# Double-buffering the second expert matmul's PSUM output for the later routing groups by reusing the scan's y bank

A Trainium2 kernel in raw Bass, reviewed for correctness before it was run.

## The reference

~~~python
import numpy as np
import jax
import jax.numpy as jnp
def _softmax(x, axis=-1):
    return jax.nn.softmax(x, axis=axis)
def _gelu(x):
    return jax.nn.gelu(x, approximate=True)
def _silu(x):
    return jax.nn.silu(x)
def _sigmoid(x):
    return jax.nn.sigmoid(x)
def _layernorm(x, axis=-1, eps=1e-05):
    m = jnp.mean(x, axis=axis, keepdims=True)
    v = jnp.var(x, axis=axis, keepdims=True)
    return (x - m) / jnp.sqrt(v + eps)
def _scatter_add(tgt, idx, src, axis=0):
    return tgt.at[idx].add(src)
def _segment_sum(src, seg, n):
    return jax.ops.segment_sum(src, seg, n)
kernel_name = 'mk_sandwich_d1_jaxref_r8_4c7486'
def setup_inputs(seed: int=0):
    np.random.seed(seed)
    _w = jnp.asarray
    def _L0_attn_setup():
        import jax, jax.numpy as jnp
        import numpy as np
        Bsz, L, D, N = (2, 256, 128, 16)
        LN_EPS = 1e-05
        key = jax.random.key(seed)
        ks = jax.random.split(key, 5)
        A_log = -jnp.broadcast_to(jnp.log(jnp.arange(1, N + 1, dtype=jnp.float32))[None, :], (D, N))
        return {'x': jax.random.normal(ks[0], (Bsz, L, D), jnp.float32), 'W_dt': jax.random.normal(ks[1], (D, D), jnp.float32) * 0.02, 'b_dt': jnp.zeros((D,), jnp.float32), 'W_B': jax.random.normal(ks[2], (N, D), jnp.float32) * 0.02, 'W_C': jax.random.normal(ks[3], (N, D), jnp.float32) * 0.02, 'D_param': jnp.ones((D,), jnp.float32), 'A_log': A_log, 'gamma': jnp.ones((D,), jnp.float32), 'beta': jnp.zeros((D,), jnp.float32)}
    _L0_attn_in = _L0_attn_setup()
    def _L0_ffn_setup():
        import jax, jax.numpy as jnp
        import numpy as np
        B, S, D, H, E = (2, 256, 128, 512, 8)
        TOP_K = 2
        key = jax.random.key(seed)
        ks = jax.random.split(key, 5)
        scale = 0.02
        return {'x': jax.random.normal(ks[0], (B, S, D), dtype=jnp.float32), 'gate_w': jax.random.normal(ks[1], (D, E), dtype=jnp.float32) * scale, 'gate_b': jnp.zeros((E,), dtype=jnp.float32), 'w1': jax.random.normal(ks[2], (E, D, H), dtype=jnp.float32) * scale, 'b1': jnp.zeros((E, H), dtype=jnp.float32), 'w2': jax.random.normal(ks[3], (E, H, D), dtype=jnp.float32) * scale, 'b2': jnp.zeros((E, D), dtype=jnp.float32)}
    _L0_ffn_in = _L0_ffn_setup()
    _d = {'L0_attn_x': _L0_attn_in['x'], 'L0_attn_W_dt': _L0_attn_in['W_dt'], 'L0_attn_b_dt': _L0_attn_in['b_dt'], 'L0_attn_W_B': _L0_attn_in['W_B'], 'L0_attn_W_C': _L0_attn_in['W_C'], 'L0_attn_D_param': _L0_attn_in['D_param'], 'L0_attn_A_log': _L0_attn_in['A_log'], 'L0_attn_gamma': _L0_attn_in['gamma'], 'L0_attn_beta': _L0_attn_in['beta'], 'L0_ffn_gate_w': _L0_ffn_in['gate_w'], 'L0_ffn_gate_b': _L0_ffn_in['gate_b'], 'L0_ffn_w1': _L0_ffn_in['w1'], 'L0_ffn_b1': _L0_ffn_in['b1'], 'L0_ffn_w2': _L0_ffn_in['w2'], 'L0_ffn_b2': _L0_ffn_in['b2']}
    _x0 = _d['L0_attn_x']
    _d['L0_attn_x'] = jax.random.normal(jax.random.fold_in(jax.random.key(seed), 1), (8, 512, 128), dtype=_x0.dtype)
    del _x0
    return _d
def reference(L0_attn_x, L0_attn_W_dt, L0_attn_b_dt, L0_attn_W_B, L0_attn_W_C, L0_attn_D_param, L0_attn_A_log, L0_attn_gamma, L0_attn_beta, L0_ffn_gate_w, L0_ffn_gate_b, L0_ffn_w1, L0_ffn_b1, L0_ffn_w2, L0_ffn_b2):
    def _L0_attn_ref(x, W_dt, b_dt, W_B, W_C, D_param, A_log, gamma, beta):
        import jax, jax.numpy as jnp
        import numpy as np
        Bsz, L, D, N = (2, 256, 128, 16)
        LN_EPS = 1e-05
        residual = x
        mu = jnp.mean(x, axis=-1, keepdims=True)
        var = jnp.var(x, axis=-1, keepdims=True)
        xn = (x - mu) * jax.lax.rsqrt(var + LN_EPS) * gamma + beta
        dt = jax.nn.softplus(xn @ W_dt.T + b_dt)
        A = -jnp.exp(A_log)
        B_in = xn @ W_B.T
        C_in = xn @ W_C.T
        A_bar = jnp.exp(dt[..., None] * A)
        Bx = dt[..., None] * B_in[:, :, None, :] * xn[..., None]
        def step(h, inputs):
            a_t, bx_t, c_t = inputs
            h = a_t * h + bx_t
            y_t = jnp.einsum('bn,bdn->bd', c_t, h)
            return (h, y_t)
        h0 = jnp.zeros((x.shape[0], D, N), x.dtype)
        _, ys = jax.lax.scan(step, h0, (jnp.transpose(A_bar, (1, 0, 2, 3)), jnp.transpose(Bx, (1, 0, 2, 3)), jnp.transpose(C_in, (1, 0, 2))))
        y = jnp.transpose(ys, (1, 0, 2)) + D_param * residual
        return y
    def _L0_ffn_ref(x, gate_w, gate_b, w1, b1, w2, b2):
        import jax, jax.numpy as jnp
        import numpy as np
        B, S, D, H, E = (2, 256, 128, 512, 8)
        TOP_K = 2
        gate_logits = jnp.einsum('bsd,de->bse', x, gate_w) + gate_b
        gate_weights = jax.nn.softmax(gate_logits, axis=-1)
        topk_values, topk_indices = jax.lax.top_k(gate_weights, TOP_K)
        hidden = jax.nn.relu(jnp.einsum('bsd,edh->bseh', x, w1) + b1)
        expert_out = jnp.einsum('bseh,ehd->bsed', hidden, w2) + b2
        sel = jnp.take_along_axis(expert_out, topk_indices[..., None], axis=2)
        return jnp.sum(topk_values[..., None] * sel, axis=2)
    x = L0_attn_x
    x = x + _layernorm(_L0_attn_ref(_layernorm(x, axis=-1), L0_attn_W_dt, L0_attn_b_dt, L0_attn_W_B, L0_attn_W_C, L0_attn_D_param, L0_attn_A_log, L0_attn_gamma, L0_attn_beta), axis=-1)
    x = x + _layernorm(_L0_ffn_ref(_layernorm(x, axis=-1), L0_ffn_gate_w, L0_ffn_gate_b, L0_ffn_w1, L0_ffn_b1, L0_ffn_w2, L0_ffn_b2), axis=-1)
    return x
_drawn_inputs = setup_inputs
def setup_inputs(seed=0):
    import zlib
    import numpy as np
    out = dict(_drawn_inputs(seed))
    spreads = {'L0_attn_b_dt': (0.0, 0.1),
     'L0_attn_D_param': (1.0, 0.2),
     'L0_attn_gamma': (1.0, 0.2),
     'L0_attn_beta': (0.0, 0.1),
     'L0_ffn_gate_b': (0.0, 0.1),
     'L0_ffn_b1': (0.0, 0.1),
     'L0_ffn_b2': (0.0, 0.1)}
    factors = {}
    for name, (base, spread) in spreads.items():
        noise = np.random.default_rng([zlib.crc32(name.encode()), seed]).standard_normal(out[name].shape)
        drawn = base * np.exp(spread * noise) if base else spread * noise
        out[name] = jnp.asarray(drawn.astype(out[name].dtype))
    for name, factor in factors.items():
        out[name] = (out[name] * factor).astype(out[name].dtype)
    return out
~~~

## The kernel before

This version passed the check below.

Parts that the change does not touch are left out, as marked.

~~~python
from contextlib import ExitStack
import concourse.bass as bass
from concourse import mybir
F32 = mybir.dt.float32
F32R = mybir.dt.float32r
BF16 = mybir.dt.bfloat16
I32 = mybir.dt.int32
U32 = mybir.dt.uint32
ALU = mybir.AluOpType
ACT = mybir.ActivationFunctionType
AX = mybir.AxisListType
P = 128
EPS = 1e-5
SEQS, T, D, N = 8, 512, 128, 16
E, HID, TOPK = 8, 512, 2
K = T // P
HC = HID // P
PAIRS = N // 2
CHUNK = 4
NC = N // CHUNK
GROUPS = (2, 2, 2, 2)
KM = K * max(GROUPS)
GROUP_OF = [g for g, n in enumerate(GROUPS) for _ in range(n)]
FIRST = [sum(GROUPS[:g]) for g in range(len(GROUPS))]
LAST = [sum(GROUPS[:g + 1]) - 1 for g in range(len(GROUPS))]
TILES = [n * K * TOPK + E - 1 for n in GROUPS]
TILE0 = [sum(TILES[:g]) for g in range(len(GROUPS) + 1)]
ALL_TILES = TILE0[-1]
SENT = len(GROUPS) - 1
SENT_ROWS = GROUPS[SENT] * T
NOWHERE = 1e6
TM = max(TILES)
SETS = 2
NX2 = 4
NW = 5
BATCH = 4
NB = 2
NMIX = 2
NYG = 2
NH = 3
NCH = 2
NA = 5
NU = 2
NBR = 4
NLATE = NU + 1
NHID = 2
NHT = 3
OUTS = 2
NO = 3
WCOLS = HID + HC
TOP_LINKS, SECOND_LINKS, START_LINKS, SLOT_LINKS = 8, 6, 9, 4
def cut(size):
    return [(g, TILE0[g] + j, min(size, n - j)) for g, n in enumerate(TILES) for j in range(0, n, size)]
LOADS = cut(BATCH)
STORES = cut(OUTS)
LOAD_OF = {q + j: m for m, (_, q, n) in enumerate(LOADS) for j in range(n)}
FIRST_SENT = min(m for m, (g, _, _) in enumerate(LOADS) if g == SENT)
SENT_STORES = [m for m, (g, _, _) in enumerate(STORES) if g == SENT]
STORE_OF = {q + j: m for m, (_, q, n) in enumerate(STORES) for j in range(n)}
END = SEQS * PAIRS
COST = {
    "stats": 1.3, "shift_all": 0.3, "gx": 0.72, "drive": 0.62, "scan": 1.16, "y_stats": 1.3, "x1": 2.45, "y_shift": 0.2,
    "gate_bias": 0.45, "softmax": 2.0, "second": 2.05, "starts": 2.4, "slots": 1.8, "mix": 3.6,
    "mix_shift": 0.4,
    "scales_all": 0.9, "norm": 1.6, "norm_u": 1.6, "skip_copy": 0.6, "channels": 0.7, "rows": 0.62, "spread": 0.4, "softplus": 2.7,
    "decay": 0.65, "y_scale": 0.6, "x1_scale": 1.4, "x2": 1.6, "gate_copy": 0.6, "gate_exp": 1.2, "weigh_copy": 0.5,
    "mix_scale": 0.6, "result": 1.6, "tile_copy": 0.6, "tile_relu": 1.12, "tile_keep": 0.4,
    "turn": 0.46, "turn_u": 0.46, "states": 0.9, "delta": 0.9, "reduce": 0.9, "gate_turn": 0.46, "gate_logits": 0.9,
    "count": 0.5, "weigh_turn": 0.46, "bias_mix": 0.9, "tile_turn": 0.46, "tile_pick": 0.05, "tile_up": 0.94, "tile_down": 0.94,
    "dt_add": 1.3, "norm_first": 0.9, "delta_first": 0.5, "dt_first": 0.65, "weigh": 2.4, "scatter": 1.27, "gather": 1.27, "add": 0.7,
    "weights_2": 0.4, "clear": 0.4, "rows_out": 0.4, "b_spread": 0.4, "tile_weights": 0.7, "tile_load": 0.4, "tile_store": 0.4,
    "tile_send": 1.27, "yg_load": 0.8, "tile_ids": 0.2, "id_shift": 0.2, "id_set": 0.3,
    "store": 0.4,
}
LANDING = 2.4
MOVES = {"weights_2": 7.2, "clear": 4.0, "rows_out": 0.15, "spread": 2.65, "b_spread": 1.4, "tile_weights": 0.85, "tile_load": 1.0,
         "store": 0.5, "scatter": 0.3, "gather": 0.3, "tile_store": 0.5, "tile_send": 0.3, "yg_load": 1.0}
HOP = 0.18
URGENCY = {
    "weights_2": 19.5, "clear": 5, "stats": 25, "scales_all": 4, "shift_all": 13, "norm": 25.5, "norm_first": 11.5,
    "turn": 21.5, "channels": 12, "states": 10, "rows": 12, "rows_out": 0, "delta": 5.5, "delta_first": 21.5,
    "softplus": 3, "gx": 7.5, "norm_u": 16.5, "turn_u": 25, "skip_copy": 22.5, "spread": 14.5, "b_spread": 9.5,
    "drive": 23.5, "decay": 5.5, "scan": 20.5, "weigh": 16, "reduce": 26.5, "y_stats": 13, "y_scale": 18, "x1": 5.5,
    "x1_scale": 25, "y_shift": 6.5, "x2": 13.5, "gate_turn": 22, "gate_copy": 1, "gate_logits": 3.5, "gate_bias": 14,
    "gate_exp": 13.5, "softmax": 8, "second": 20.5, "count": 9, "starts": 14.5, "slots": 6.5, "scatter": 15.5,
    "id_shift": 14.5, "id_set": 28, "tile_ids": 7, "tile_load": 27, "tile_turn": 26.5, "tile_copy": 28,
    "tile_weights": 12.5, "tile_pick": 7, "tile_up": 45.5, "tile_relu": 36, "tile_down": 12, "tile_keep": 4,
    "tile_send": 0, "tile_store": 12.5, "weigh_turn": 33, "weigh_copy": 22.5, "yg_load": 29.5, "gather": 22.5,
    "bias_mix": 23.5, "mix": 25, "mix_scale": 20.5, "mix_shift": 7, "result": 26, "add": 0, "store": 2.5, "dt_add": 7.5,
    "dt_first": 5,
}
WARM, WARM_UP, HEAD_WARM, TURN_WARM = 0.26, 16.0, 14, 2
BUSY_UNTIL = {"DVE": 6.1, "ACT": 6.4, "PE": 7.0, "POOL": 2.7, "SP": 8.5}
PAIR_READS = ("gx", "softmax", "second", "starts", "slots", "y_shift")
POOL_READS = ("weigh", "dt_add")
ROW_DMA, ROW_GAP = ("scatter", "gather", "tile_send"), 1.3
ON = {
    "DVE": "norm_first dt_first stats shift_all gx drive scan y_stats x1 gate_bias softmax second starts slots y_shift mix mix_shift add tile_ids id_shift",
    "ACT": "id_set scales_all norm norm_u skip_copy channels rows softplus decay y_scale x1_scale x2 gate_copy gate_exp weigh_copy "
           "mix_scale result tile_copy tile_relu tile_keep",
    "PE": "turn turn_u states delta delta_first reduce gate_turn gate_logits count weigh_turn bias_mix tile_turn tile_pick tile_up tile_down",
    "POOL": "dt_add weigh scatter gather tile_send",
    "SP": "weights_2 clear rows_out b_spread spread tile_weights tile_load tile_store yg_load store",
}
ENGINE = {kind: engine for engine, kinds in ON.items() for kind in kinds.split()}
def tasks(alone):
    todo = {}
    def at(kind, i, part, *after):
        todo[kind, i, part] = (URGENCY[kind], [a for a in after if a in todo or a[1] >= 0])
    def scan_of(n):
        return ("scan", n, 1)
    def dt_of(b):
        return ("dt_add" if b else "dt_first", b, 0)
    def before(n, h, far):
        return (2 * n + h - far) // 2, (2 * n + h - far) % 2
    at("weights_2", 0, 0, scan_of(2 * PAIRS), *(("clear", i, 0) for i in range(SETS)))
    for i in range(SETS):
        at("clear", i, 0, scan_of(4 + 4 * i))
    for b in range(1, SEQS):
        at("stats", b, 0)
    at("scales_all", 0, 0, *(("stats", b, 0) for b in range(1, SEQS)))
    at("shift_all", 0, 0, ("scales_all", 0, 0))
    for b in range(SEQS):
        n0 = PAIRS * b
        due = scan_of(n0 - PAIRS)
        if b:
            at("norm", b, 0, ("shift_all", 0, 0), due)
        else:
            at("norm_first", 0, 0)
        at("turn", b, 0, ("norm" if b else "norm_first", b, 0))
        at("channels", b, 0, ("turn", b, 0), ("gx", b - 2, 0))
        at("states", b, 0, ("channels", b, 0))
        at("rows", b, 0, ("states", b, 0), ("rows_out", b - 2, 0))
        at("rows_out", b, 0, ("rows", b, 0), ("b_spread", n0 - PAIRS - 1, 0), ("spread", b - 2, NC - 1))
        if b:
            at("delta", b, 0, ("rows", b, 0))
        else:
            at("delta_first", 0, 0, ("states", 0, 0))
        at("softplus", b, 0, ("delta" if b else "delta_first", b, 0), *([dt_of(b - 1)] if b else []))
        at(*dt_of(b), ("softplus", b, 0), ("decay", n0 - PAIRS - 1, 1))
        at("gx", b, 0, dt_of(b), ("drive", n0 - 1, 1))
# ... lines 142 to 163 left out
        at("gate_exp", b, 0, ("gate_bias", b, 0))
    at("y_shift", 0, 0, ("x1", SEQS - 1, 0))
    for g in range(len(GROUPS)):
        at("softmax", g, 0, *(("gate_exp", b, 0) for b in range(FIRST[g], LAST[g] + 1)))
# ... lines 168 to 171 left out
        for b in range(FIRST[g], LAST[g] + 1):
            for r in range(TOPK * K):
                at("scatter", b, r, ("slots", g, 0), ("clear", g % SETS, 0),
                   *([("id_shift" if r >= K else "id_set", b, 0)] if g == SENT else []),
                   *(("tile_load", m, 0) for m, (gg, _, _) in enumerate(LOADS) if gg == g - SETS))
            if g == SENT:
                at("id_set", b, 0, *(("scatter", b - NX2, r) for r in range(TOPK * K)))
                at("id_shift", b, 0, *(("scatter", b, r) for r in range(K)))
        for m, (gg, q, n) in enumerate(LOADS):
            if gg == g:
                if g == SENT:
                    at("tile_ids", m, 0, ("tile_load", m, 0))
                at("tile_load", m, 0, ("tile_turn", m - NB, 0), *([("tile_ids", m - NB, 0)] if LOADS[m - NB][0] == SENT else []),
                   *(("scatter", b, r) for b in range(FIRST[g], LAST[g] + 1) for r in range(TOPK * K)))
                at("tile_turn", m, 0, ("tile_load", m, 0), ("tile_copy", m - 1, 0))
                at("tile_copy", m, 0, ("tile_turn", m, 0),
                   *([("tile_up", LOADS[m - NB][1] + LOADS[m - NB][2] - 1, 0)] if m >= NB else []))
        for q in range(TILE0[g], TILE0[g + 1]):
            at("tile_weights", q, 0, ("slots", g, 0), ("tile_relu", q - NW, 0))
            at("tile_pick", q, 0, ("slots", g, 0), ("tile_turn", LOAD_OF[q], 0), ("tile_up", q - 1, 0))
            at("tile_up", q, 0, ("tile_copy", LOAD_OF[q], 0), ("tile_weights", q, 0), ("tile_up", q - 1, 0),
               *((("tile_relu", q - NLATE - NHID, 0), scan_of(END - 1)) if q >= alone else (("tile_relu", q - NHID, 0),)))
            at("tile_relu", q, 0, ("tile_up", q, 0), ("tile_down", q - NHT, 0))
            m = STORE_OF[q]
            at("tile_down", q, 0, ("tile_relu", q, 0), ("tile_pick", q, 0), ("tile_keep", m - 1, 0), ("weights_2", 0, 0),
               ("tile_down", q - 1, 0))
            if q == STORES[m][1] + STORES[m][2] - 1:
                kept = [("tile_send", STORES[m - NO][1] + j, 0) for j in range(STORES[m - NO][2])] if m - NO in SENT_STORES else [
                    ("tile_store", m - NO, 0)]
                at("tile_keep", m, 0, ("tile_down", q, 0), *kept)
                if g == SENT:
                    for j in range(STORES[m][2]):
                        at("tile_send", STORES[m][1] + j, 0, ("tile_keep", m, 0), ("tile_ids", LOAD_OF[STORES[m][1] + j], 0))
                else:
                    at("tile_store", m, 0, ("tile_keep", m, 0))
        for b in range(FIRST[g], LAST[g] + 1):
            at("weigh_turn", b, 0, ("slots", g, 0), ("bias_mix", b - 2, 0))
            at("weigh_copy", b, 0, ("weigh_turn", b, 0))
            if g == SENT:
                at("yg_load", b, 0, ("weigh", END - 1, 0), *(("tile_send", q, 0) for q in range(TILE0[g], TILE0[g + 1])))
            for r in range(TOPK * K if g != SENT else 0):
                at("gather", b, r, *([("weigh", END - 1, 0)] if b >= NYG else []),
                   *(("tile_store", m, 0) for m, (gg, _, _) in enumerate(STORES) if gg == g))
            at("bias_mix", b, 0, ("weigh_copy", b, 0), ("store", b - NMIX, 0), ("slots", len(GROUPS) - 1, 0),
               *([("yg_load", b, 0)] if g == SENT else (("gather", b, r) for r in range(TOPK * K))))
            at("mix", b, 0, ("bias_mix", b, 0), ("slots", len(GROUPS) - 1, 0))
            at("mix_scale", b, 0, ("mix", b, 0))
# ... lines 219 to 221 left out
            at("store", b, 0, ("add", b, 0))
    return todo
MISC_USE = {"turn": "channels", "states": "rows", "delta": "softplus", "turn_u": "skip_copy", "gate_turn": "gate_copy",
            "gate_logits": "gate_bias", "count": "starts", "weigh_turn": "weigh_copy", "bias_mix": "mix", "tile_turn": "tile_copy"}
def order():
    alone = ALL_TILES
    for _ in range(2):
        steps = planned(alone)
        last = max(time for time, kind, i, _ in steps if kind == "scan") + COST["scan"]
        alone = 1 + max(i for time, kind, i, _ in steps if kind == "tile_up" and time < last)
    return planned(alone), alone
def paced(steps):
    scans = max(time for time, kind, _, _ in steps if kind == "scan")
# ... lines 235 to 340 left out
def program(nc, x, w_dt_t, w_bc_t, b_dt, d_param, a_log, gamma, beta, gate_w, gate_b, w1_rows, w2, b2, out):
    slots_in = [nc.dram_tensor(f"slots_in{i}", [TM * P, D + 1], F32, kind="Internal").ap() for i in range(SETS)]
    slots_out = [nc.dram_tensor(f"slots_out{g}", [n * P, D], F32, kind="Internal").ap() for g, n in enumerate(TILES) if g != SENT]
    yg_dram = nc.dram_tensor("yg_dram", [TOPK * SENT_ROWS + TILES[SENT] * P, D], F32, kind="Internal").ap()
    rows_dram = [nc.dram_tensor(f"rows_dram{i}", [2 * N, T], F32, kind="Internal").ap() for i in range(2)]
    x_in = x.rearrange("b (k p) d -> b p k d", p=P)
    x_out = out.rearrange("b (k p) d -> b p k d", p=P)
    with ExitStack() as ctx:
        def sb(name, shape, dt=F32):
            return ctx.enter_context(nc.sbuf_tensor(name, shape, dt))
        def bank(name, n=1):
            return ctx.enter_context(nc.psum_tensor(name, [P, 512 * n], F32))
# ... lines 353 to 460 left out
        names = """pool_set dve_set small small_w small_a w2_in decay_exp decay_set zero_set stats moments logs scales
            x_shift normed normed_u turned_u skip_ready turned xa_ready rows_ps rows_ready z_ps sp_read sp_abs sp_exp sp_log
            dt_ready gx_ready decayed driven scanned weighed reduced y_stats y_mom y_log y_scale
            x1_ready x1_stats x1_mom x1_log x1_scale x1_shift x2_ready x2_turned x2_copied logits_ps logits_ready
            route_neg route_max route_exp top_chain second_chain mask_ready prefix_ready start_chain prefix_used
            slot_chain routed chosen_ready g_turned g_copied bias_ps mix_half mix_ready mix_stats mix_mom mix_log
            mix_scale shift_half mix_shift result_ready out_ready tile_turned tile_ready tile_hid hid_t_ready
            tile_out tile_copied clear_set y_shifted id_ready id_shifted dst_ready""".split()
        s = {n: ctx.enter_context(nc.semaphore(n)) for n in names}
        x_loaded = [ctx.enter_context(nc.semaphore(f"x_loaded{i}")) for i in range(SEQS)]
        rows_stored = [ctx.enter_context(nc.semaphore(f"rows_stored{i}")) for i in range(2)]
        b_loaded = [ctx.enter_context(nc.semaphore(f"b_loaded{i}")) for i in range(NBR)]
        c_loaded = [ctx.enter_context(nc.semaphore(f"c_loaded{i}")) for i in range(NC)]
        scattered = [ctx.enter_context(nc.semaphore(f"scattered{i}")) for i in range(NX2)]
        gathered = [ctx.enter_context(nc.semaphore(f"gathered{i}")) for i in range(SEQS)]
        w_loaded = [ctx.enter_context(nc.semaphore(f"w_loaded{i}")) for i in range(NW)]
        tile_loaded = [ctx.enter_context(nc.semaphore(f"tile_loaded{i}")) for i in range(NB)]
        sent = [ctx.enter_context(nc.semaphore(f"sent{i}")) for i in range(NO)]
        stored = [ctx.enter_context(nc.semaphore(f"stored{i}")) for i in range(NO)]
        written = [ctx.enter_context(nc.semaphore(f"written{i}")) for i in range(NMIX)]
        zeroed = [ctx.enter_context(nc.semaphore(f"zeroed{i}")) for i in range(SETS)]
        steps, alone = order()
        pace = paced(steps)
        pairs = pairs_ended(steps)
        def after(eng, sem, n):
            if n > 0:
                eng.wait_ge(sem, n)
        def chain(eng, sem, per, index):
            n = [0]
            def link(ins):
                n[0] += 1
                ins.then_inc(sem, 1)
                eng.wait_ge(sem, per * index + n[0])
            return link
        def hidden(q):
            if q < alone:
                return hid_ps[q % NHID]
            free = u_ps + [gx_ps] + [hid_ps[(alone + i) % NHID] for i in range(NHID)]
            return free[(q - alone) % len(free)]
        def walk(parts):
            for _, kind, i, part in steps:
                if kind in parts:
                    parts[kind](i, part)
        def yg(b):
            if b < NYG:
                return yg_first[:, b]
            i = b - NYG
            return c_rep[:].rearrange("p q n t -> p (q n t)")[:, i * TOPK * T:(i + 1) * TOPK * T].rearrange("p (r d) -> p r d", d=D)
        def blank():
            return w2_f[:, 0:TM * (D + 1)]
        def x2_sent(eng, b):
            after(eng, scattered[b % NX2], 16 * TOPK * K * (b // NX2 + 1))
        def tiles_sent(o, last):
            return sum(STORES[m][2] for m in SENT_STORES if m % NO == o and m <= last)
        def out_free(eng, m):
            if m in SENT_STORES:
                eng.wait_ge(sent[m % NO], 16 * tiles_sent(m % NO, m))
            else:
                eng.wait_ge(stored[m % NO], 16 * (m // NO + 1))
        def loads_done(eng, g):
            last = max(m for m, (gg, _, _) in enumerate(LOADS) if gg == g)
            for i in range(NB):
                eng.wait_ge(tile_loaded[i], 16 * ((last - i) // NB + 1))
        def group_stored(eng, g):
            last = max(m for m, (gg, _, _) in enumerate(STORES) if gg == g)
            for o in range(NO):
                after(eng, stored[o], 16 * ((last - o) // NO + 1))
        block = ctx.enter_context(nc.Block())
        @block.sync
        def _(sp):
            def weights_2(_, __):
                for i in range(SETS):
                    sp.wait_ge(zeroed[i], 16)
# ... lines 534 to 580 left out
            def tile_store(m, _):
                g, q, n = STORES[m]
                sp.wait_ge(s["tile_copied"], m + 1)
                j = q - TILE0[g]
                sp.dma_start(slots_out[g][j * P:(j + n) * P, :].rearrange("(j p) d -> p j d", p=P),
                             ot[:, m % NO, 0:n * D].rearrange("p (j d) -> p j d", d=D)).then_inc(stored[m % NO], 16)
            def yg_load(b, _):
                for o in range(NO):
                    sp.wait_ge(sent[o], 16 * tiles_sent(o, len(STORES)))
                sp.wait_ge(s["weighed"], END)
                for c in range(TOPK):
# ... lines 592 to 594 left out
            def store(b, _):
                sp.wait_ge(s["out_ready"], b + 1)
                sp.dma_start(x_out[b], mix[:, b % NMIX]).then_inc(written[b % NMIX], 16)
            sp.dma_start(x1[:, 0:K], x_in[0]).then_inc(x_loaded[0], 16)
            for dst, src in ((w_bc[:], w_bc_t), (w_dt[:], w_dt_t)):
                sp.dma_start(dst, src).then_inc(s["small_w"], 16)
            for b in range(1, SEQS):
                sp.dma_start(x1[:, K * b:K * (b + 1)], x_in[b]).then_inc(x_loaded[b], 16)
            for dst, src in ((gate[:], gate_w), (b2_f[:], b2), (gate_bias[:], gate_b[None, :].to_broadcast([P, E]))):
                sp.dma_start(dst, src).then_inc(s["small"], 16)
            walk(dict(weights_2=weights_2, clear=clear, rows_out=rows_out, b_spread=b_spread, spread=spread, tile_weights=tile_weights,
                      tile_load=tile_load, tile_store=tile_store, yg_load=yg_load, store=store))
            for i in range(NMIX):
                sp.wait_ge(written[i], 16 * (SEQS // NMIX))
        @block.gpsimd
        def _(pool):
# ... lines 611 to 643 left out
            def scatter(b, r):
# ... lines 645 to 650 left out
                if g == SENT and r % K == 0:
                    pool.wait_ge(s["id_shifted"] if r else s["id_ready"], b - FIRST[g] + 1)
                tiles_out(b, r, "scatter")
                nc.gpsimd.indirect_dma_start(
# ... lines 655 to 667 left out
            def tile_send(q, _):
                m = STORE_OF[q]
                pool.wait_ge(s["tile_copied"], m + 1)
                pool.wait_ge(s["dst_ready"], LOAD_OF[q] - FIRST_SENT + 1)
                j, i = q - STORES[m][1], q - TILE0[SENT]
                nc.gpsimd.indirect_dma_start(
                    out=yg_dram, out_offset=bass.IndirectOffsetOnAxis(dst[:, i:i + 1], 0),
                    in_=ot[:, m % NO, j * D:(j + 1) * D], in_offset=None).then_inc(sent[m % NO], 16)
            nc.gpsimd.memset(ident[:], 0.0)
            nc.gpsimd.memset(before[:], 1.0)
# ... lines 678 to 691 left out
        def _(act):
# ... lines 693 to 727 left out
            def rows_copy(b, _):
                act.wait_ge(s["rows_ps"], b + 1)
                after(act, rows_stored[b % 2], 16 * (b // 2))
                nc.scalar.activation(rows[:, b % 2], misc[0:2 * N, :], ACT.Copy).then_inc(s["rows_ready"], 1)
            def softplus(b, _):
                act.wait_ge(s["z_ps"], b + 1)
# ... lines 734 to 754 left out
            def x1_scale(b, _):
                act.wait_ge(s["x1_mom"], b + 1)
                nc.scalar.activation(lv_1[:], mv_1[:, :, 1], ACT.Ln, bias=eps[:, 0:1])
                nc.scalar.activation(nm_1[:], mv_1[:, :, 0], ACT.Copy, scale=-1.0).then_inc(s["x1_log"], 1)
                act.wait_ge(s["x1_log"], b + 1)
                nc.scalar.activation(rs_1[:], lv_1[:], ACT.Exp, scale=-0.5).then_inc(s["x1_scale"], 1)
# ... lines 761 to 772 left out
            def id_set(b, _):
# ... lines 774 to 776 left out
                nc.scalar.activation(x2[:, b % NX2, :, D], id_i[:, K * (b - FIRST[SENT]):K * (b - FIRST[SENT] + 1)],
                                     ACT.Copy).then_inc(s["id_ready"], 1)
            def gate_copy(b, _):
                act.wait_ge(s["x2_turned"], b + 1)
                after(act, s["logits_ps"], b)
                nc.scalar.activation(x2_t[:], misc[:], ACT.Copy).then_inc(s["x2_copied"], 1)
            def gate_exp(b, _):
                act.wait_ge(s["route_max"], b + 1)
                nc.scalar.activation(r_neg[:], r_max[:], ACT.Copy, scale=-1.0).then_inc(s["route_neg"], 1)
                act.wait_ge(s["route_neg"], b + 1)
                at = K * (b - FIRST[GROUP_OF[b]])
# ... lines 788 to 790 left out
            def weigh_copy(b, _):
                act.wait_ge(s["g_turned"], b + 1)
                after(act, s["bias_ps"], b - 1)
                nc.scalar.activation(gt[:, b % 2], misc[0:E, :], ACT.Copy).then_inc(s["g_copied"], 1)
            def tile_copy(m, _):
                g, q, n = LOADS[m]
                act.wait_ge(s["tile_turned"], m + 1)
                if m >= NB:
                    act.wait_ge(s["tile_hid"], LOADS[m - NB][1] + LOADS[m - NB][2])
                nc.scalar.activation(xt_t[:, m % NB, 0:n * P], misc[:, 0:n * P], ACT.Copy).then_inc(s["tile_ready"], 1)
            def tile_relu(q, _):
                act.wait_ge(s["tile_hid"], q + 1)
                after(act, s["tile_out"], q - NHT + 1)
                for c in range(HC):
                    last = nc.scalar.activation(hid_t[:, q % NHT, c * P:(c + 1) * P], hidden(q)[:, c * P:(c + 1) * P],
                                                ACT.Relu, bias=w_tile[:, q % NW, HID + c:HID + c + 1])
                last.then_inc(s["hid_t_ready"], 1)
            def tile_keep(m, _):
                g, q, n = STORES[m]
                act.wait_ge(s["tile_out"], q + n)
                if m >= NO:
                    out_free(act, m - NO)
                nc.scalar.activation(ot[:, m % NO, 0:n * D], out_ps[:, 0:n * D], ACT.Copy).then_inc(s["tile_copied"], 1)
            def mix_scale(b, _):
                act.wait_ge(s["mix_mom"], b + 1)
                rsqrt(mv_m[:, :, 1], lv_m[:], rs_m[:], s["mix_log"], s["mix_scale"], b + 1)
            def result(b, _):
                act.wait_ge(s["mix_shift"], b + 1)
                for k in range(K):
                    last = nc.scalar.activation(mix[:, b % NMIX, k], mix[:, b % NMIX, k], ACT.Identity, bias=nb_f[:, k:k + 1],
                                                scale=rs_m[:, k:k + 1])
                last.then_inc(s["result_ready"], 1)
            act.preload_act_table_set("natural_log_exp_and_others")
            for dst, src in ((gam[:], gamma[:, None]), (bet[:], beta[:, None]), (decay[:], a_log), (bdt[:], b_dt[:, None]),
                             (skip[:], d_param[:, None])):
                act.dma_start(dst, src).then_inc(s["small_a"], 16)
            act.wait_ge(s["dve_set"], 1)
            scales(0, 1, 1)
            act.wait_ge(s["small_a"], 16 * 5)
            nc.scalar.activation(decay[:], decay[:], ACT.Exp).then_inc(s["decay_exp"], 1)
            walk(dict(scales_all=lambda _, __: scales(1, SEQS, 2), norm=norm, norm_u=norm_u, skip_copy=skip_copy, channels=channels, rows=rows_copy,
                      softplus=softplus, decay=decay_, y_scale=y_scale, x1_scale=x1_scale, x2=x2_norm,
                      gate_copy=gate_copy, id_set=id_set, gate_exp=gate_exp, weigh_copy=weigh_copy, tile_copy=tile_copy,
                      tile_relu=tile_relu, tile_keep=tile_keep, mix_scale=mix_scale, result=result))
        @block.vector
        def _(dve):
# ... lines 837 to 844 left out
            def stats(b, _):
                dve.wait_ge(x_loaded[b], 16)
                moments(lambda k: x1[:, K * b + k, :], st[:, b], mv[:, b], s["stats"], s["moments"], b + 1)
            def shift_x(lo, hi, n):
                dve.wait_ge(s["scales"], n)
# ... lines 850 to 880 left out
            def x1_sum(b, _):
                dve.wait_ge(s["y_scale"], b + 1)
                for k in range(K):
                    last = nc.vector.scalar_tensor_tensor(out=x1[:, K * b + k], in0=y_ps[:, k * P:(k + 1) * P], scalar=rs_y[:, b, k:k + 1],
                                                          in1=x1[:, K * b + k], op0=ALU.mult, op1=ALU.add)
                last.then_inc(s["x1_ready"], 1)
                dve.wait_ge(s["x1_ready"], b + 1)
                moments(lambda k: x1[:, K * b + k, :], st_1, mv_1, s["x1_stats"], s["x1_mom"], b + 1)
            def gate_bias_(b, _):
# ... lines 890 to 961 left out
            def mix_sum(b, _):
                dve.wait_ge(gathered[b], 16 * (TOPK if GROUP_OF[b] == SENT else TOPK * K))
                dve.wait_ge(s["bias_ps"], b + 1)
                after(dve, written[b % NMIX], 16 * (b // NMIX))
# ... lines 966 to 1030 left out
        def _(pe):
# ... lines 1032 to 1035 left out
            def misc_free(kind, n):
                if written_for:
                    last, count = written_for[-1]
                    for sem in misc_readers[last]:
                        pe.wait_ge(s[sem], count)
                written_for.append((kind, n))
            def turn_x(b, _):
                pe.wait_ge(s["normed"], b + 1)
                misc_free("turn", b + 1)
                for k in range(K):
# ... lines 1046 to 1048 left out
            def turn_u(b, _):
                pe.wait_ge(s["normed_u"], b + 1)
                misc_free("turn_u", b + 1)
                for k in range(K):
# ... lines 1053 to 1055 left out
            def states(b, _):
                pe.wait_ge(s["xa_ready"], b + 1)
                misc_free("states", b + 1)
                nc.tensor.matmul(misc[0:2 * N, :], w_bc[:], xa[:, b % 2], start=True, stop=True).then_inc(s["rows_ps"], 1)
            def delta(b, _):
                if b:
                    misc_free("delta", b + 1)
                z = misc if b else hid_ps[0]
                nc.tensor.matmul(z[:], w_dt[:], xa[:, b % 2], start=True, stop=True).then_inc(s["z_ps"], 1)
            def reduce(n, _):
                b, r = n // PAIRS, n % PAIRS
                if r == 0:
                    after(pe, s["x1_ready"], b)
                    nc.tensor.matmul(y_ps[:], none[0:1], none[0:1, 0:1].to_broadcast([1, T]), start=True, stop=False)
                    pe.wait_ge(s["skip_ready"], b + 1)
                    for k in range(K):
                        nc.tensor.matmul(y_ps[:, k * P:(k + 1) * P], u_t[:, b % 2, k * P:(k + 1) * P], ident[:], start=False,
                                         stop=False, is_transpose=True)
                pe.wait_ge(s["weighed"], n + 1)
                for h in range(2):
                    for k in range(K):
# ... lines 1077 to 1079 left out
            def gate_turn(b, _):
                pe.wait_ge(s["x2_ready"], b + 1)
                misc_free("gate_turn", b + 1)
                for k in range(K):
# ... lines 1084 to 1086 left out
            def gate_logits(b, _):
                misc_free("gate_logits", b + 1)
                if b == 0:
                    pe.wait_ge(s["small"], 16 * 3)
                pe.wait_ge(s["x2_copied"], b + 1)
                for k in range(K):
                    last = nc.tensor.matmul(misc[:, k * E:(k + 1) * E], x2_t[:, k * P:(k + 1) * P], gate[:], start=True,
                                            stop=True)
                last.then_inc(s["logits_ps"], 1)
            def count(g, _):
                kk = K * GROUPS[g]
                pe.wait_ge(s["mask_ready"], g + 1)
                misc_free("count", g + 1)
                m = mask[:, 0:kk].rearrange("p k e -> p (k e)")
                nc.tensor.matmul(misc[:, 0:kk * E], before[:], m, start=True, stop=True)
                nc.tensor.matmul(misc[:, kk * E:2 * kk * E], ones[:], m, start=True, stop=True).then_inc(s["prefix_ready"], 1)
            def weigh_turn(b, _):
                g = GROUP_OF[b]
                pe.wait_ge(s["chosen_ready"], g + 1)
                misc_free("weigh_turn", b + 1)
                for k in range(K):
# ... lines 1108 to 1110 left out
            def bias_mix(b, _):
                pe.wait_ge(s["g_copied"], b + 1)
                misc_free("bias_mix", b + 1)
                for k in range(K):
                    last = nc.tensor.matmul(misc[:, k * P:(k + 1) * P], gt[:, b % 2, k * P:(k + 1) * P], b2_f[:], start=True, stop=True)
                last.then_inc(s["bias_ps"], 1)
            def tile_turn(m, _):
                g, q, n = LOADS[m]
                pe.wait_ge(tile_loaded[m % NB], 16 * (m // NB + 1))
                misc_free("tile_turn", m + 1)
                for j in range(n):
                    last = nc.tensor.matmul(misc[:, j * P:(j + 1) * P], xt[:, m % NB, j, 0:D], ident[:], start=True, stop=True,
                                            is_transpose=True)
                last.then_inc(s["tile_turned"], 1)
            def warm(_, y_open):
                nc.tensor.matmul(y_ps[:] if y_open else out_ps[:], none[:], none[:, 0:1].to_broadcast([P, T]),
                                 start=not y_open, stop=not y_open)
            picked = {}
            def tile_pick(q, _):
                g = max(g for g in range(len(GROUPS)) if TILE0[g] <= q)
                if q == TILE0[g]:
                    pe.wait_ge(s["routed"], g + 1)
                    pe.wait_ge(s["w2_in"], 16)
                picked[q] = pe.value_load(expert[0:1, q:q + 1], min_val=0, max_val=E - 1)
            def tile_up(q, _):
                m = LOAD_OF[q]
                j = q - LOADS[m][1]
                if j == 0:
                    pe.wait_ge(s["tile_ready"], m + 1)
                pe.wait_ge(w_loaded[q % NW], 16 * (q // NW + 1))
                if q >= alone:
                    pe.wait_ge(s["scanned"], 2 * END)
                after(pe, s["hid_t_ready"], q - (NLATE + NHID if q >= alone else NHID) + 1)
                for c in range(HC):
                    last = nc.tensor.matmul(hidden(q)[:, c * P:(c + 1) * P], w_tile[:, q % NW, c * P:(c + 1) * P],
                                            xt_t[:, m % NB, j * P:(j + 1) * P], start=True, stop=True)
                last.then_inc(s["tile_hid"], 1)
            def tile_down(q, _):
                m = STORE_OF[q]
                j = q - STORES[m][1]
                pe.wait_ge(s["hid_t_ready"], q + 1)
                if j == 0:
                    after(pe, s["tile_copied"], m)
                e = picked.pop(q)
                for c in range(HC):
                    last = nc.tensor.matmul(out_ps[:, j * D:(j + 1) * D], hid_t[:, q % NHT, c * P:(c + 1) * P],
                                            w2_f[:, bass.ds(e * HC * D + c * D, D)], start=(c == 0), stop=(c == HC - 1))
                last.then_inc(s["tile_out"], 1)
            pe.wait_ge(s["zero_set"], 1)
            for i in range(HEAD_WARM):
                warm(i, 0)
            pe.wait_ge(s["pool_set"], 2)
            turn_x(0, 0)
            for i in range(TURN_WARM):
                warm(i, 0)
            pe.wait_ge(s["small_w"], 16 * 2)
            walk(dict(turn=lambda b, r: turn_x(b, r) if b else None, delta_first=delta, turn_u=turn_u, states=states, delta=delta, reduce=reduce,
                      gate_turn=gate_turn, gate_logits=gate_logits, count=count, weigh_turn=weigh_turn, bias_mix=bias_mix,
                      warm=warm, tile_turn=tile_turn, tile_pick=tile_pick, tile_up=tile_up, tile_down=tile_down))
def kernel(**inputs):
    import numpy as np
    import concourse.bacc as bacc
    from concourse.bass_utils import run_bass_kernel_spmd
    a = {k: np.asarray(v) for k, v in inputs.items()}
    arrays = {
        "x": a["L0_attn_x"],
        "w_dt_t": a["L0_attn_W_dt"].T,
# ... lines 1178 to 1191 left out
    args = [nc.dram_tensor(k, v.shape, mybir.dt.from_np(v.dtype), kind="ExternalInput").ap() for k, v in arrays.items()]
    out = nc.dram_tensor("out", (SEQS, T, D), F32, kind="ExternalOutput").ap()
# ... lines 1194 to 1197 left out
~~~

## The change

After the last sequence's `x1`, the bank `y_ps` holds nothing that is still needed. The change lets the expert down-projection use it as a second output bank for groups 2 and 3: odd stores go to `y_ps`, even stores to `out_ps`. `tile_down` then waits for the copy two stores back instead of the previous one, so PE can fill one bank while ScalarE empties the other. The planner's dependencies and the PE's waits change together, with an added dependency on the last `x1`.

~~~diff
--- before.py
+++ after.py
@@ -30,8 +30,9 @@
 SENT_ROWS = GROUPS[SENT] * T
 NOWHERE = 1e6
 TM = max(TILES)
 SETS = 2
+TWO_BANKS = 2
 NX2 = 4
 NW = 5
 BATCH = 4
 NB = 2
@@ -102,8 +103,10 @@
     "POOL": "dt_add weigh scatter gather tile_send",
     "SP": "weights_2 clear rows_out b_spread spread tile_weights tile_load tile_store yg_load store",
 }
 ENGINE = {kind: engine for engine, kinds in ON.items() for kind in kinds.split()}
+def two_banks(m):
+    return STORES[m][0] >= TWO_BANKS
 def tasks(alone):
     todo = {}
     def at(kind, i, part, *after):
         todo[kind, i, part] = (URGENCY[kind], [a for a in after if a in todo or a[1] >= 0])
@@ -192,9 +195,9 @@
             at("tile_up", q, 0, ("tile_copy", LOAD_OF[q], 0), ("tile_weights", q, 0), ("tile_up", q - 1, 0),
                *((("tile_relu", q - NLATE - NHID, 0), scan_of(END - 1)) if q >= alone else (("tile_relu", q - NHID, 0),)))
             at("tile_relu", q, 0, ("tile_up", q, 0), ("tile_down", q - NHT, 0))
             m = STORE_OF[q]
-            at("tile_down", q, 0, ("tile_relu", q, 0), ("tile_pick", q, 0), ("tile_keep", m - 1, 0), ("weights_2", 0, 0),
+            at("tile_down", q, 0, ("tile_relu", q, 0), ("tile_pick", q, 0), *([("tile_keep", m - 2, 0), ("x1", SEQS - 1, 0)] if two_banks(m) else [("tile_keep", m - 1, 0)]), ("weights_2", 0, 0),
                ("tile_down", q - 1, 0))
             if q == STORES[m][1] + STORES[m][2] - 1:
                 kept = [("tile_send", STORES[m - NO][1] + j, 0) for j in range(STORES[m - NO][2])] if m - NO in SENT_STORES else [
                     ("tile_store", m - NO, 0)]
@@ -496,8 +499,10 @@
             if q < alone:
                 return hid_ps[q % NHID]
             free = u_ps + [gx_ps] + [hid_ps[(alone + i) % NHID] for i in range(NHID)]
             return free[(q - alone) % len(free)]
+        def out_bank(m):
+            return y_ps if two_banks(m) and m % 2 else out_ps
         def walk(parts):
             for _, kind, i, part in steps:
                 if kind in parts:
                     parts[kind](i, part)
@@ -809,9 +814,9 @@
                 g, q, n = STORES[m]
                 act.wait_ge(s["tile_out"], q + n)
                 if m >= NO:
                     out_free(act, m - NO)
-                nc.scalar.activation(ot[:, m % NO, 0:n * D], out_ps[:, 0:n * D], ACT.Copy).then_inc(s["tile_copied"], 1)
+                nc.scalar.activation(ot[:, m % NO, 0:n * D], out_bank(m)[:, 0:n * D], ACT.Copy).then_inc(s["tile_copied"], 1)
             def mix_scale(b, _):
                 act.wait_ge(s["mix_mom"], b + 1)
                 rsqrt(mv_m[:, :, 1], lv_m[:], rs_m[:], s["mix_log"], s["mix_scale"], b + 1)
             def result(b, _):
@@ -1149,12 +1154,14 @@
                 m = STORE_OF[q]
                 j = q - STORES[m][1]
                 pe.wait_ge(s["hid_t_ready"], q + 1)
                 if j == 0:
-                    after(pe, s["tile_copied"], m)
+                    after(pe, s["tile_copied"], m - 1 if two_banks(m) else m)
+                    if two_banks(m):
+                        pe.wait_ge(s["x1_ready"], SEQS)
                 e = picked.pop(q)
                 for c in range(HC):
-                    last = nc.tensor.matmul(out_ps[:, j * D:(j + 1) * D], hid_t[:, q % NHT, c * P:(c + 1) * P],
+                    last = nc.tensor.matmul(out_bank(m)[:, j * D:(j + 1) * D], hid_t[:, q % NHT, c * P:(c + 1) * P],
                                             w2_f[:, bass.ds(e * HC * D + c * D, D)], start=(c == 0), stop=(c == HC - 1))
                 last.then_inc(s["tile_out"], 1)
             pe.wait_ge(s["zero_set"], 1)
             for i in range(HEAD_WARM):
~~~

## The check

The check is the build for the chip, then a run in the instruction-level simulator with its race detector on. The run must end, and the outputs must be finite and agree with the reference within bounds. The ways it can end:

A. it passes
B. a data race: two accesses to the same memory (SBUF, PSUM or DRAM) that nothing orders, a PSUM bank conflict among them
C. a semaphore race: a wait that different increments can meet, or an increment or clear that is not ordered with a wait and can change what the wait sees
D. deadlock or hang: instructions wait on each other for ever, whether the build finds the cycle, the simulator stops, or the run times out
E. NaN or inf turns up in an output or on the way
F. wrong values: finite, but they differ from the reference by more than the check allows
G. a read of memory that was never written or still holds another tile's data, or an access out of bounds
H. the build refuses the kernel: no space, an operand or instruction that the hardware rules do not allow, or a check of the builder such as low-precision accumulation
I. the chip stops the program with an error

## The review, before the run

**Counts.** Each group has 2·4·2 + 7 = 23 tiles, and `cut(OUTS)` gives 12 stores per group, the last holding one tile. Stores 0–11 are group 0, 12–23 group 1, 24–35 group 2 and 36–47 group 3. `two_banks(m)` is true from m = 24, whose first tile is q = 46.

**Taking over `y_ps`.** The old readers are `y_stats` and `x1_sum` on VectorE. `x1_sum` increments `x1_ready` once per sequence, on its last read of `y_ps`. `pe.wait_ge(s["x1_ready"], SEQS)` therefore waits for all eight. The old code already protects the next `reduce` with this semaphore. `hidden(q)` uses `u_ps`, `gx_ps` and `hid_ps`, never `y_ps`. Safe.

**Accumulation.** `start=(c == 0)` clears the bits of the whole bank, but the j = 0 columns are finished before j = 1 starts. This matches the use of `out_ps`. Shapes agree: `tile_keep` reads `out_bank(m)[:, 0:n * D]`, which is what was written.

**Steady state.** Within groups 2 and 3, store m shares a bank with m − 2. `after(pe, s["tile_copied"], m - 1)` means stores 0..m−2 have been copied, which is the right count. m = 25 waits for 24 copies and is the first user of `y_ps`. The step from 35 to 36 alternates correctly.

**The entry, m = 24.** Store 23 is not two-bank, so it lives in `out_ps`. Store 24 is even, so `out_bank(24)` is also `out_ps`. The previous user of that bank is m − 1, not m − 2. PE now waits only for `tile_copied >= 23`, which covers stores 0..22. `tile_keep(23)`, the ScalarE read of `out_ps`, is not covered. The planner has the same hole: `tile_down(46)` depends on `tile_keep(22)` and `x1(7)`, not on `tile_keep(23)`. The old code waited for 24 copies.

**Indirect ordering.** PE also waits for `x1_ready >= 8`, and `x1(7)` waits for `y_scale(7)` on ScalarE. If the plan puts `tile_keep(23)` before `y_scale(7)`, ScalarE's program order closes the hole. The other route is `hid_t_ready >= 47`. But `tile_relu(46)` needs only `tile_down(43)`, so it can precede `tile_keep(23)`, which needs `tile_down(45)`.

**Which comes first.** The `COST` entries give VectorE about 37 µs per sequence, so scans end near 315 µs. Group 0's tiles can start near 150 µs, after their scatters. From then until scans end, ScalarE has roughly 90 µs of scan and routing work. The 46 tiles of groups 0 and 1 need about 1.5 µs each, or 69 µs. That is about 160 µs in a window of about 165 µs. Any idle time pushes the last group 1 tiles past `x1(7)`. `tile_keep` has urgency 4. In that regime `tile_down(46)` follows `tile_down(45)` with nothing ordering it after `tile_keep(23)`. PE then writes the bank × quadrants that ScalarE is reading, which the Trainium skill's PSUM page describes as a collision the hardware does not arbitrate. The planner's body is not shown, so this is an estimate.

**Deadlock.** The new x1 wait is mirrored in the plan. `tile_turn(15)` can hold `misc` until `tile_up(53)`, which now depends on `x1(7)`. By then the `misc` users that `x1(7)` needs should be finished. Small risk.

**`tile_keep` order.** Two copies can now be ready together. The dependencies in `tasks` do not name `tile_keep(m - 1)` as a predecessor, but the copies should stay in store order.

**Warm matmuls.** `warm` writes `out_ps` or an open `y_ps`. It appears to belong to the early phase, before any two-bank store.

**Numerics.** Unchanged.

The least trusted place is the hand-over of `out_ps` from store 23 to store 24.

A 40%, B 49%, C 2%, D 4%, E 1%, F 2%, G 1%, H 1%, I 0%

Forecast: B

## The result

The version failed with a data race.

~~~text
PsumBankConflict: PSUM bank conflict (core 0): PE WRITE(out_ps) and the earlier Activation READ(out_ps) both use PSUM bank 5, partitions 0-31, and nothing orders them: the earlier instruction is Activation instruction #640 and engine PE is only synchronized with Activation instructions through #639. Two engines may not access one 2048-byte PSUM bank within the same 32-partition quadrant at the same time, reads included and whether or not their bytes overlap (here partitions 0-127 on Activation and 0-127 on PE): the bank is one single-ported RAM per partition and the hardware does not arbitrate. On trn2 the NEFF runs to completion and NRT reports TRAINIUM_NC_ERROR_TYPE_PSUM_COLLISION (NRT_EXEC_COMPLETED_WITH_ERR, code 1004), a colliding read can return corrupted data and a colliding Activation or DVE write is mostly dropped; measured for every pairing of a PE write, an Activation read or write and a DVE read or write in one block, clean across quadrants and across banks. Order the two with a semaphore wait, or put them on different banks. (neuron-cc's scheduler fences such pairs, in a pass concourse does not run; Tile serializes the accesses to each PSUM bank.)
Prior Instruction I-3877 : ACT Activation wait:S[stored2]>=112 out=[dt.float32@ot_set+512:[[768, 128], [1, 128]]] in=[dt.float32@out_ps_set:[[512, 128], [1, 128]], 0, 1, 0] func=ActivationFunctionType.Copy  update:S[tile_copied]++1
Current Instruction I-9667 :  PE Matmult out=[dt.float32@out_ps_set:[[512, 128], [1, 128]]] in=[dt.float32@w2_f_set:R[PE_tmp_9665][[4096, 128], [1, 128]], dt.float32@hid_t_set+512:[[1536, 128], [1, 128]]] start_tensor_calc=True stop_tensor_calc=False tile_size=(128, 128) tile_position=(0, 0) 
~~~

## The repair

A later version passed the same check. Against the failing version:

~~~diff
--- before.py
+++ after.py
@@ -100,18 +100,19 @@
     "ACT": "id_set scales_all norm norm_u skip_copy channels rows softplus decay y_scale x1_scale x2 gate_copy gate_exp weigh_copy "
            "mix_scale result tile_copy tile_relu tile_keep",
     "PE": "turn turn_u states delta delta_first reduce gate_turn gate_logits count weigh_turn bias_mix tile_turn tile_pick tile_up tile_down",
     "POOL": "dt_add weigh scatter gather tile_send",
     "SP": "weights_2 clear rows_out b_spread spread tile_weights tile_load tile_store yg_load store",
 }
 ENGINE = {kind: engine for engine, kinds in ON.items() for kind in kinds.split()}
 def two_banks(m):
     return STORES[m][0] >= TWO_BANKS
+FIRST_LATE = min(m for m in range(len(STORES)) if two_banks(m))
 def tasks(alone):
     todo = {}
     def at(kind, i, part, *after):
         todo[kind, i, part] = (URGENCY[kind], [a for a in after if a in todo or a[1] >= 0])
     def scan_of(n):
         return ("scan", n, 1)
     def dt_of(b):
         return ("dt_add" if b else "dt_first", b, 0)
     def before(n, h, far):
@@ -495,19 +496,19 @@
                 ins.then_inc(sem, 1)
                 eng.wait_ge(sem, per * index + n[0])
             return link
         def hidden(q):
             if q < alone:
                 return hid_ps[q % NHID]
             free = u_ps + [gx_ps] + [hid_ps[(alone + i) % NHID] for i in range(NHID)]
             return free[(q - alone) % len(free)]
         def out_bank(m):
-            return y_ps if two_banks(m) and m % 2 else out_ps
+            return y_ps if two_banks(m) and m % 2 == FIRST_LATE % 2 else out_ps
         def walk(parts):
             for _, kind, i, part in steps:
                 if kind in parts:
                     parts[kind](i, part)
         def yg(b):
             if b < NYG:
                 return yg_first[:, b]
             i = b - NYG
             return c_rep[:].rearrange("p q n t -> p (q n t)")[:, i * TOPK * T:(i + 1) * TOPK * T].rearrange("p (r d) -> p r d", d=D)
~~~

## Which parts matter

Each of these was run through the same check:

- only the part of the repair at lines 109 to 109 (from `def tasks(alone):`) of the failing version: failed with a data race, as before

## Why

The fault is at the boundary between one-bank and two-bank stores. `two_banks(m)` becomes true at m = 24. From there PE waits for one copy fewer: `after(pe, s["tile_copied"], m - 1 if two_banks(m) else m)`. That relaxed count covers the last store in the bank only if store m uses a different bank from store m − 1. The bank choice, `return y_ps if two_banks(m) and m % 2 else out_ps`, breaks this at the entry. Store 23 is not two-bank and uses `out_ps`. Store 24 is two-bank but even, so it uses `out_ps` too.

The message identifies both sides.

- **The ScalarE read.** It waits for `stored2` at 112, writes `ot` at offset 512 and reads one tile of 128 columns. In `tile_keep`, offset 512 with slots of 256 means m % 3 = 2, and one column block means the last store of a group. For m = 23, `out_free` waits on `stored[20 % 3]` for 16·(20 // 3 + 1) = 112. Stores 11 and 35 would give 48 and 176. So this is `tile_keep(23)`, holding tile q = 45.
- **The PE write.** It reads `hid_t` at offset 512, so q % 3 = 1 and c = 0, and writes `out_ps` from column 0, so j = 0. Tile 46, the first of store 24, fits: 46 % 3 = 1.

`tile_down(46)` itself makes PE wait for three things.

1. `tile_copied` at 23, which covers stores 0 to 22.
2. `x1_ready` at 8.
3. `hid_t_ready` at 47, which covers `tile_relu(46)`.

The third wait would have covered `tile_keep(23)` if ScalarE ran the keep first. It did not: PE is synchronized only through ScalarE instruction #639 and the keep is #640, so `tile_relu(46)` lies at or before #639. If the detector follows waits through VectorE, the same holds for `y_scale(7)`. Nothing forbids that order, since `tile_relu(46)` needs `tile_out` only at 44 while `tile_keep(23)` needs it at 46. The planner leaves the same gap: `tile_down(46)` depends on `tile_keep(22)`, not on `tile_keep(23)`.

The two accesses touch the same columns, 0 to 127. The missing order is therefore a write over data not yet copied out, as well as a bank conflict.

The cure is the new condition in `out_bank`, `m % 2 == FIRST_LATE % 2`. `FIRST_LATE` is 24, so store 24 goes to `y_ps`, guarded by `x1_ready`. Store 25 goes to `out_ps` and waits for 24 copies, which covers store 23. Every later store again follows the user two stores back. This is a real cure: the bank assignment now matches the wait, and no wait changed.

The definition of `FIRST_LATE` only supplies the number. Run alone it failed as before, because nothing used it. The `out_bank` line was not run alone, and it needs the name defined. Keeping the old parity and making only store 24 wait for m copies, in PE and in the planner, should also close the gap (not run).

The evidence does not show which ScalarE instruction is #639, nor the plan's times.

## On a chip

Yes, it can do harm: the Trainium skill's PSUM page says a PE write and a ScalarE read of one bank and quadrant at the same time are not arbitrated, raise `PSUM_COLLISION` (status 1004) and can spoil the read. By the code the write also lands on the very columns of tile 45 that `tile_keep(23)` still has to copy, so that tile could be lost without an overlap in the same cycle. No chip run is shown.

## The review in hindsight

The review was right in both letter and place. The step that decided it was following the entry store separately from the steady state: "The previous user of that bank is m − 1, not m − 2." It then computed the wait as 23 copies and named `tile_keep(23)` as the uncovered read, which is the instruction in the message.

It also saw that the third wait need not help, because `tile_relu(46)` needs only `tile_down(43)` and can come before the keep. The message confirms this.

One weakness is the 40% left on a pass, which rested on rough sums of `COST` entries to guess whether `tile_keep(23)` would precede `y_scale(7)`. Those sums could not settle the order, and the review said so. The `URGENCY` entries, 36 for `tile_relu` against 4 for `tile_keep`, bore on the order of the relu and the keep, though the planner that uses them is not printed. The review quoted only the 4, and only in passing.

## What to carry to other kernels

When one buffer becomes two partway through a run, check the first use after the switch by itself, with its actual index. A wait relaxed from "previous" to "two back" covers that first use by itself only if the last use before the switch sits in the other buffer, so derive the parity from the first index after the switch. An order that comes only from another wait and a scheduler's instruction order lasts only as long as that schedule does. Here a planner with the same missing dependency was free to put the relu ahead of the copy.
